# Loading the attention-mask constants as float32 and casting them to bfloat16 on chip during set-up

A Trainium2 kernel in raw Bass, reviewed for correctness before it was run.

## The reference

~~~python
import numpy as np
import jax
import jax.numpy as jnp
def _softmax(x, axis=-1):
    return jax.nn.softmax(x, axis=axis)
def _gelu(x):
    return jax.nn.gelu(x, approximate=True)
def _silu(x):
    return jax.nn.silu(x)
def _sigmoid(x):
    return jax.nn.sigmoid(x)
def _layernorm(x, axis=-1, eps=1e-05):
    m = jnp.mean(x, axis=axis, keepdims=True)
    v = jnp.var(x, axis=axis, keepdims=True)
    return (x - m) / jnp.sqrt(v + eps)
def _scatter_add(tgt, idx, src, axis=0):
    return tgt.at[idx].add(src)
def _segment_sum(src, seg, n):
    return jax.ops.segment_sum(src, seg, n)
kernel_name = 'mk_decoder_postln_d2_seqx_r8_db3805'
def setup_inputs(seed: int=0):
    np.random.seed(seed)
    _w = jnp.asarray
    def _rec_inputs():
        import jax
        import jax.numpy as jnp
        _rk = jax.random.key(seed)
        x = -0.0005207 + 1.001 * jax.random.normal(jax.random.fold_in(_rk, 1), (64, 64, 128), jnp.float32)
        _lenS = 64 - jax.random.randint(jax.random.fold_in(_rk, 7), (64,), 0, max(1, 64 // 4) + 1, jnp.int32)
        _lenS2 = 64 - jax.random.randint(jax.random.fold_in(_rk, 8), (64,), 0, max(1, 64 // 4) + 1, jnp.int32)
        _ctx_512P = jax.random.normal(jax.random.fold_in(_rk, 11), (64, 16, 64), jnp.float32)
        _ctx_512c = jax.random.dirichlet(jax.random.fold_in(_rk, 511), 0.3 * jnp.ones((16,), jnp.float32), (64, 64))
        _ctx_512t = jnp.einsum('bsk,bkd->bsd', _ctx_512c, _ctx_512P)
        _ctx_512t = _ctx_512t * jax.lax.rsqrt(jnp.mean(jnp.square(_ctx_512t)) + 1e-12) * 0.953939
        ctx_512 = 0.502058 + 0.29099 * (_ctx_512t + 0.3 * jax.random.normal(jax.random.fold_in(_rk, 611), (64, 64, 64), jnp.float32))
        itok_BxS2xS_0_7 = jax.random.randint(jax.random.fold_in(_rk, 12), (64, 64, 64), 0, 8, jnp.int32)
        return (x, ctx_512, itok_BxS2xS_0_7)
    x, ctx_512, itok_BxS2xS_0_7 = _rec_inputs()
    def _L0_attn_setup():
        import jax, jax.numpy as jnp
        import numpy as np
        D = 128
        H = 16
        key = jax.random.key(seed)
        ks = jax.random.split(key, 5)
        x = jax.random.normal(ks[0], (2, 256, D), dtype=jnp.float32)
        s = 0.02
        W_attn = jax.random.normal(ks[1], (D, 3 * D), dtype=jnp.float32) * s
        b_attn = jnp.zeros((3 * D,), dtype=jnp.float32)
        W_proj = jax.random.normal(ks[2], (D, D), dtype=jnp.float32) * s
        b_proj = jnp.zeros((D,), dtype=jnp.float32)
        return {'x': x, 'W_attn': W_attn, 'b_attn': b_attn, 'W_proj': W_proj, 'b_proj': b_proj}
    _L0_attn_all = _L0_attn_setup()
    _L0_attn_in = {k: v for k, v in _L0_attn_all.items() if k in ('W_attn', 'b_attn', 'W_proj', 'b_proj')}
    del _L0_attn_all
    def _L0_xattn_setup():
        import jax, jax.numpy as jnp
        import numpy as np
        key = jax.random.key(seed)
        k1, k2, k3, k4, k5 = jax.random.split(key, 5)
        B, K, S, E, I, D = (4, 2, 64, 8, 128, 256)
        x = jax.random.normal(k1, (B, S, I), dtype=jnp.float32)
        weights = jax.random.uniform(k2, (B, K, S), dtype=jnp.float32)
        ensembles = jax.random.randint(k3, (B, K, S), 0, E, dtype=jnp.int64)
        lim1 = float(np.sqrt(6.0 / (D + I)))
        proj_in = jax.random.uniform(k4, (E, D, I), dtype=jnp.float32, minval=-lim1, maxval=lim1)
        proj_out = jax.random.uniform(k5, (E, I, D), dtype=jnp.float32, minval=-lim1, maxval=lim1)
        return {'x': x, 'weights': weights, 'ensembles': ensembles, 'proj_in': proj_in, 'proj_out': proj_out}
    _L0_xattn_all = _L0_xattn_setup()
    _L0_xattn_in = {k: v for k, v in _L0_xattn_all.items() if k in ('proj_in', 'proj_out')}
    del _L0_xattn_all
    def _L0_ffn_setup():
        import jax, jax.numpy as jnp
        import numpy as np
        D_MODEL = 128
        N_EXPERTS = 8
        TOP_K = 2
        key = jax.random.key(seed)
        ks = jax.random.split(key, 8)
        d, e = (D_MODEL, N_EXPERTS)
        s = 1.0 / np.sqrt(d)
        return {'x': jax.random.normal(ks[0], (4, 256, d), dtype=jnp.float32), 'W_gate': jax.random.uniform(ks[1], (d, e), jnp.float32, -s, s), 'b_gate': jax.random.uniform(ks[2], (e,), jnp.float32, -s, s), 'W1': jax.random.uniform(ks[3], (e, d, d), jnp.float32, -s, s), 'b1': jax.random.uniform(ks[4], (e, d), jnp.float32, -s, s), 'W2': jax.random.uniform(ks[5], (e, d, d), jnp.float32, -s, s), 'b2': jax.random.uniform(ks[6], (e, d), jnp.float32, -s, s)}
    _L0_ffn_all = _L0_ffn_setup()
    _L0_ffn_in = {k: v for k, v in _L0_ffn_all.items() if k in ('W_gate', 'b_gate', 'W1', 'b1', 'W2', 'b2')}
    del _L0_ffn_all
    def _L1_attn_setup():
        import jax, jax.numpy as jnp
        import numpy as np
        key = jax.random.key(seed)
        x = jax.random.normal(key, (8, 512, 128), dtype=jnp.float32)
        return {'x': x}
    _L1_attn_all = _L1_attn_setup()
    _L1_attn_in = {k: v for k, v in _L1_attn_all.items() if k in ()}
    del _L1_attn_all
    def _L1_xattn_setup():
        import jax, jax.numpy as jnp
        import numpy as np
        B, LQ, LK = (8, 256, 256)
        QD, KD, VD = (128, 64, 64)
        key = jax.random.key(seed)
        ks = jax.random.split(key, 9)
        s = 0.02
        return {'query': jax.random.normal(ks[0], (B, LQ, QD), jnp.float32), 'key': jax.random.normal(ks[1], (B, LK, KD), jnp.float32), 'value': jax.random.normal(ks[2], (B, LK, VD), jnp.float32), 'Wq': jax.random.normal(ks[3], (QD, QD), jnp.float32) * s, 'bq': jnp.zeros((QD,), jnp.float32), 'Wk': jax.random.normal(ks[4], (KD, QD), jnp.float32) * s, 'bk': jnp.zeros((QD,), jnp.float32), 'Wv': jax.random.normal(ks[5], (VD, QD), jnp.float32) * s, 'bv': jnp.zeros((QD,), jnp.float32)}
    _L1_xattn_all = _L1_xattn_setup()
    _L1_xattn_in = {k: v for k, v in _L1_xattn_all.items() if k in ('Wq', 'bq', 'Wk', 'bk', 'Wv', 'bv')}
    del _L1_xattn_all
    def _L1_ffn_setup():
        import jax, jax.numpy as jnp
        import numpy as np
        N_EMBD = 128
        NUM_EXPERTS = 8
        TOP_K = 2
        D_FF = 4 * N_EMBD
        B, S = (4, 256)
        key = jax.random.key(seed)
        ks = jax.random.split(key, 7)
        scale = lambda fan_in: 1.0 / np.sqrt(fan_in)
        x = jax.random.normal(ks[0], (B, S, N_EMBD), dtype=jnp.float32)
        W_router = jax.random.normal(ks[1], (N_EMBD, NUM_EXPERTS), dtype=jnp.float32) * scale(N_EMBD)
        b_router = jnp.zeros((NUM_EXPERTS,), dtype=jnp.float32)
        W1 = jax.random.normal(ks[2], (NUM_EXPERTS, N_EMBD, D_FF), dtype=jnp.float32) * scale(N_EMBD)
        b1 = jnp.zeros((NUM_EXPERTS, D_FF), dtype=jnp.float32)
        W2 = jax.random.normal(ks[3], (NUM_EXPERTS, D_FF, N_EMBD), dtype=jnp.float32) * scale(D_FF)
        b2 = jnpp = jnp.zeros((NUM_EXPERTS, N_EMBD), dtype=jnp.float32)
        return {'x': x, 'W_router': W_router, 'b_router': b_router, 'W1': W1, 'b1': b1, 'W2': W2, 'b2': b2}
    _L1_ffn_all = _L1_ffn_setup()
    _L1_ffn_in = {k: v for k, v in _L1_ffn_all.items() if k in ('W_router', 'b_router', 'W1', 'b1', 'W2', 'b2')}
    del _L1_ffn_all
    return {'x': x, 'ctx_512': ctx_512, 'itok_BxS2xS_0_7': itok_BxS2xS_0_7, 'L0_attn_W_attn': _L0_attn_in['W_attn'], 'L0_attn_b_attn': _L0_attn_in['b_attn'], 'L0_attn_W_proj': _L0_attn_in['W_proj'], 'L0_attn_b_proj': _L0_attn_in['b_proj'], 'L0_xattn_proj_in': _L0_xattn_in['proj_in'], 'L0_xattn_proj_out': _L0_xattn_in['proj_out'], 'L0_ffn_W_gate': _L0_ffn_in['W_gate'], 'L0_ffn_b_gate': _L0_ffn_in['b_gate'], 'L0_ffn_W1': _L0_ffn_in['W1'], 'L0_ffn_b1': _L0_ffn_in['b1'], 'L0_ffn_W2': _L0_ffn_in['W2'], 'L0_ffn_b2': _L0_ffn_in['b2'], 'L1_xattn_Wq': _L1_xattn_in['Wq'], 'L1_xattn_bq': _L1_xattn_in['bq'], 'L1_xattn_Wk': _L1_xattn_in['Wk'], 'L1_xattn_bk': _L1_xattn_in['bk'], 'L1_xattn_Wv': _L1_xattn_in['Wv'], 'L1_xattn_bv': _L1_xattn_in['bv'], 'L1_ffn_W_router': _L1_ffn_in['W_router'], 'L1_ffn_b_router': _L1_ffn_in['b_router'], 'L1_ffn_W1': _L1_ffn_in['W1'], 'L1_ffn_b1': _L1_ffn_in['b1'], 'L1_ffn_W2': _L1_ffn_in['W2'], 'L1_ffn_b2': _L1_ffn_in['b2']}
def reference(x, ctx_512, itok_BxS2xS_0_7, L0_attn_W_attn, L0_attn_b_attn, L0_attn_W_proj, L0_attn_b_proj, L0_xattn_proj_in, L0_xattn_proj_out, L0_ffn_W_gate, L0_ffn_b_gate, L0_ffn_W1, L0_ffn_b1, L0_ffn_W2, L0_ffn_b2, L1_xattn_Wq, L1_xattn_bq, L1_xattn_Wk, L1_xattn_bk, L1_xattn_Wv, L1_xattn_bv, L1_ffn_W_router, L1_ffn_b_router, L1_ffn_W1, L1_ffn_b1, L1_ffn_W2, L1_ffn_b2):
    import jax
    import jax.numpy as jnp
    def _L0_attn_ref(x, W_attn, b_attn, W_proj, b_proj):
        import jax, jax.numpy as jnp
        import numpy as np
        D = 128
        H = 16
        B, S, E = x.shape
        hd = E // H
        qkv = x @ W_attn + b_attn
        q, k, v = jnp.split(qkv, 3, axis=-1)
        q = q.reshape(B, S, H, hd).transpose(0, 2, 1, 3)
        k = k.reshape(B, S, H, hd).transpose(0, 2, 1, 3)
        v = v.reshape(B, S, H, hd).transpose(0, 2, 1, 3)
        att = jnp.einsum('bhqd,bhkd->bhqk', q, k) * (1.0 / jnp.sqrt(jnp.float32(hd)))
        causal = jnp.tril(jnp.ones((S, S), dtype=bool))
        att = jnp.where(causal, att, -jnp.inf)
        att = jax.nn.softmax(att, axis=-1)
        y = jnp.einsum('bhqk,bhkd->bhqd', att, v)
        y = y.transpose(0, 2, 1, 3).reshape(B, S, E)
        return y @ W_proj + b_proj
    def _L0_xattn_ref(x, weights, ensembles, proj_in, proj_out):
        import jax, jax.numpy as jnp
        import numpy as np
        E = proj_in.shape[0]
        h = jax.nn.relu(jnp.einsum('edi,bsi->bsed', proj_in, x))
        o = jnp.einsum('eid,bsed->bsei', proj_out, h)
        onehot = jax.nn.one_hot(ensembles, E, dtype=x.dtype)
        gate = jnp.einsum('bks,bkse->bse', weights, onehot)
        return jnp.einsum('bsei,bse->bsi', o, gate)
    def _L0_ffn_ref(x, W_gate, b_gate, W1, b1, W2, b2):
        import jax, jax.numpy as jnp
        import numpy as np
        D_MODEL = 128
        N_EXPERTS = 8
        TOP_K = 2
        B, T, d = x.shape
        xf = x.reshape(-1, d)
        scores = xf @ W_gate + b_gate
        topk_val, topk_idx = jax.lax.top_k(scores, TOP_K)
        onehot = jax.nn.one_hot(topk_idx, N_EXPERTS, dtype=xf.dtype)
        w = jnp.einsum('nk,nke->ne', topk_val, onehot)
        h = jax.nn.relu(jnp.einsum('nd,edh->neh', xf, W1) + b1)
        y = jnp.einsum('neh,ehd->ned', h, W2) + b2
        out = jnp.einsum('ned,ne->nd', y, w)
        return out.reshape(B, T, d)
    def _L1_attn_ref(x):
        import jax, jax.numpy as jnp
        import numpy as np
        B, T, C = x.shape
        tril = jnp.tril(jnp.ones((T, T), dtype=jnp.float32))
        attn = jnp.where(tril == 0, -jnp.inf, jnp.zeros((T, T), dtype=jnp.float32))
        attn = jax.nn.softmax(attn, axis=-1)
        return jnp.einsum('ts,bsc->btc', attn, x)
    def _L1_xattn_ref(query, key, value, Wq, bq, Wk, bk, Wv, bv):
        import jax, jax.numpy as jnp
        import numpy as np
        B, LQ, LK = (8, 256, 256)
        QD, KD, VD = (128, 64, 64)
        q = jnp.einsum('bld,de->ble', query, Wq) + bq
        k = jnp.einsum('bld,de->ble', key, Wk) + bk
        v = jnp.einsum('bld,de->ble', value, Wv) + bv
        scores = jnp.einsum('bqe,bke->bqk', q, k)
        attn = jax.nn.softmax(scores, axis=-1)
        out = jnp.einsum('bqk,bke->bqe', attn, v)
        return out
    def _L1_ffn_ref(x, W_router, b_router, W1, b1, W2, b2):
        import jax, jax.numpy as jnp
        import numpy as np
        N_EMBD = 128
        NUM_EXPERTS = 8
        TOP_K = 2
        D_FF = 4 * N_EMBD
        B, S = (4, 256)
        Bv, Sv, D = x.shape
        flat_x = x.reshape(-1, D)
        T = flat_x.shape[0]
        logits = flat_x @ W_router + b_router
        top_vals, top_idx = jax.lax.top_k(logits, TOP_K)
        neg_inf = jnp.full_like(logits, -jnp.inf)
        sparse_logits = neg_inf.at[jnp.arange(T)[:, None], top_idx].set(top_vals)
        router_weights = jax.nn.softmax(sparse_logits, axis=-1)
        final_output = jnp.zeros_like(flat_x)
        for e in range(NUM_EXPERTS):
            expert_mask = jnp.any(top_idx == e, axis=-1)
            h = jax.nn.relu(flat_x @ W1[e] + b1[e])
            y = h @ W2[e] + b2[e]
            w = router_weights[:, e] * expert_mask.astype(x.dtype)
            final_output = final_output + y * w[:, None]
        return final_output.reshape(Bv, Sv, D)
    x = _layernorm(x + _L0_attn_ref(x, L0_attn_W_attn, L0_attn_b_attn, L0_attn_W_proj, L0_attn_b_proj), axis=-1)
    x = _layernorm(x + _L0_xattn_ref(x, ctx_512, itok_BxS2xS_0_7, L0_xattn_proj_in, L0_xattn_proj_out), axis=-1)
    x = _layernorm(x + _L0_ffn_ref(x, L0_ffn_W_gate, L0_ffn_b_gate, L0_ffn_W1, L0_ffn_b1, L0_ffn_W2, L0_ffn_b2), axis=-1)
    x = _layernorm(x + _L1_attn_ref(x), axis=-1)
    x = _layernorm(x + _L1_xattn_ref(x, ctx_512, ctx_512, L1_xattn_Wq, L1_xattn_bq, L1_xattn_Wk, L1_xattn_bk, L1_xattn_Wv, L1_xattn_bv), axis=-1)
    x = _layernorm(x + _L1_ffn_ref(x, L1_ffn_W_router, L1_ffn_b_router, L1_ffn_W1, L1_ffn_b1, L1_ffn_W2, L1_ffn_b2), axis=-1)
    return x
_drawn_inputs = setup_inputs
def setup_inputs(seed=0):
    import zlib
    import numpy as np
    out = dict(_drawn_inputs(seed))
    spreads = {'L0_attn_b_attn': (0.0, 0.1),
     'L0_attn_b_proj': (0.0, 0.1),
     'L1_xattn_bq': (0.0, 0.8),
     'L1_xattn_bk': (0.0, 0.8),
     'L1_xattn_bv': (0.0, 0.1),
     'L1_ffn_b_router': (0.0, 0.1),
     'L1_ffn_b1': (0.0, 0.1),
     'L1_ffn_b2': (0.0, 0.1)}
    factors = {'L1_xattn_Wq': 5.546, 'L1_xattn_Wk': 4.942}
    for name, (base, spread) in spreads.items():
        noise = np.random.default_rng([zlib.crc32(name.encode()), seed]).standard_normal(out[name].shape)
        drawn = base * np.exp(spread * noise) if base else spread * noise
        out[name] = jnp.asarray(drawn.astype(out[name].dtype))
    for name, factor in factors.items():
        out[name] = (out[name] * factor).astype(out[name].dtype)
    return out
~~~

## The kernel before

This version passed the check below.

Parts that the change does not touch are left out, as marked.

~~~python
from contextlib import ExitStack
import concourse.bass as bass
from concourse import mybir
F32 = mybir.dt.float32
F32R = mybir.dt.float32r
BF16 = mybir.dt.bfloat16
I32 = mybir.dt.int32
U32 = mybir.dt.uint32
ALU = mybir.AluOpType
ACT = mybir.ActivationFunctionType
AX = mybir.AxisListType
P = 128
D = 128
S = 64
TILES = 4
G = TILES * P
SEQS = G // S
STREAMS = 2
H = 16
HD = D // H
PAIRS = H // 2
E = 8
CD = 64
VW = 4 * HD + 2
LIGHT = 4
EPS = 1e-5
LNS = 6
CHUNKS = {2: 2, 3: 1, 6: 4}
ATT_SCALE = float(HD) ** -0.5
CLEARED = 1 + 2 * STREAMS
CONSTS_IN = 32
ATT_PACK = [("ident", P, P), ("parity", P, 2), ("pair_mask", P, PAIRS), ("vmask", P, D), ("outmask", P, 2),
            ("mean_w", P, P), ("iota", P, E), ("eps", P, 1), ("w_attn", P, 3 * D),
            ("b_attn", P, 3), ("w_proj", P, D), ("b_proj", 1, D), ("w_xk", CD, D), ("b_xk", P, 1), ("w_xv", CD, D)]
FFN_PACK = [("w_xq", P, D), ("b_xq", P, 1), ("b_xv", P, D)] + [
    x for st in (3, 6) for x in ((f"b_in{st}", P, E * CHUNKS[st]), (f"b_out{st}", E, D),
                                 (f"w_gate{st}", P, E), (f"b_gate{st}", P, E))]
MASK_PACK = [("identb", P, P), ("causal", P, PAIRS * S)]
def width(columns):
    return sum(n for _, _, n in columns)
PIECE = 512
PIECES = sum(CHUNKS.values()) * E * P // PIECE
SPLIT_EARLY = (CHUNKS[2] + CHUNKS[3]) * E * P // PIECE
def piece_at(k):
    a = k * PIECE
    for st, n in CHUNKS.items():
        if a < n * E * P:
            return st, a
        a -= n * E * P
SPLIT = (0, 1, 4)
WHOLE = (1, 3, 4)
EXP_LN_SET = "natural_log_exp_and_others"
def norm(s, n):
    turn = [("ln_turn", s, n)] if n in SPLIT + WHOLE else []
    return [("ln_stats", s, n), ("ln_scale", s, n)] + turn + ([("ln_split", s, n)] if n in SPLIT else [])
def attention(s):
    out = [("att_in", s), ("ctx_in", s), ("att_qk", s), ("att_v", s), ("ctx_kv", s)]
    out += [("att_keys", s, 0), ("att_keys", s, 1)]
    for b in range(SEQS + 2):
        if b < SEQS:
            out.append(("att_scores", s, b))
        if b in (2, 4):
            out.append(("att_keys", s, b // 2 + 1))
        if 1 <= b <= SEQS:
            out.append(("att_turn", s, b - 1))
        if b >= 2:
            out.append(("att_values", s, b - 2))
        if b == SEQS // 2 + 2:
            out.append(("att_join", s, 0))
# ... lines 70 to 109 left out
LIGHT_USES = {"att_in": 1, "att_qk": 2, "att_v": 2, "ctx_in": 2, "ctx_kv": 2, "att_scores": 1, "att_turn": 1,
              "att_values": 1, "att_join": 1, "att_out": 1, "ln_turn": 1, "router": 1, "gateT": 1, "biases": 1,
              "cummean": 1, "x_q": 1, "x_scores": 1, "x_turn": 1, "x_values": 2}
LINKS = {"att_scores": 1, "att_values": 2, "ln_stats": 2, "ln_scale": 3, ("router", 3): 5, ("router", 6): 8,
# ... lines 114 to 140 left out
def decoder(nc, t):
# ... lines 142 to 148 left out
    with ExitStack() as ctx:
        def sb(name, shape, dt=F32):
            return ctx.enter_context(nc.sbuf_tensor(name, shape, dt))
        def sem(name):
            return ctx.enter_context(nc.semaphore(name))
        def sems(name, n):
            return [sem(f"{name}{i}") for i in range(n)]
        def cut(tile, columns):
            out, at = {}, 0
            for name, rows, n in columns:
                out[name] = tile[0:rows, at:at + n]
                at += n
            return out
        att_pack = sb("att_pack", [P, width(ATT_PACK)])
        ffn_pack = sb("ffn_pack", [P, width(FFN_PACK)])
        mask_pack = sb("mask_pack", [P, width(MASK_PACK)], BF16)
        small = cut(att_pack, ATT_PACK) | cut(ffn_pack, FFN_PACK) | cut(mask_pack, MASK_PACK)
        ident, parity, pair_mask, vmask, outmask = (small[k] for k in ("ident", "parity", "pair_mask", "vmask", "outmask"))
        mean_w, iota, eps = (small[k] for k in ("mean_w", "iota", "eps"))
        w_attn, b_attn, w_proj, b_proj = (small[k] for k in ("w_attn", "b_attn", "w_proj", "b_proj"))
        w_xq, b_xq, w_xk, b_xk, w_xv, b_xv = (small[k] for k in ("w_xq", "b_xq", "w_xk", "b_xk", "w_xv", "b_xv"))
        identb, causal = small["identb"], small["causal"]
        b_in, b_out, w_gate, b_gate = ({st: small[f"{k}{st}"] for st in (3, 6)}
                                       for k in ("b_in", "b_out", "w_gate", "b_gate"))
# ... lines 173 to 190 left out
        gate2 = each("gate2", [P, TILES, E])
        xkT = each("xkT", [P, G])
        xv = each("xv", [P, TILES, D + 2])
        probs2 = each("probs2", [P, TILES, P])
        stats = each("stats", [P, TILES, 6])
        meanvar = each("meanvar", [P, TILES, 2])
        var_eps = each("var_eps", [P, TILES])
        ln_var = each("ln_var", [P, TILES])
        rough = each("rough", [P, TILES])
        newton = each("newton", [P, 2, TILES])
        rstd = each("rstd", [P, TILES])
        q_m = sb("q_m", [P, SEQS, 2, S])
        kT = sb("kT", [P, SEQS, S])
        k_x = sb("k_x", [P, 2, 2, PAIRS, S])
        v_x = sb("v_x", [P, SEQS, TILES, VW])
        row_max = sb("row_max", [P, 2, PAIRS])
        shifted = sb("shifted", [P, 2, PAIRS, S])
        probs = shifted[:].rearrange("p r a k -> p r (a k)")
        probsT = sb("probsT", [P, 2, TILES, P])
        inv_sum = sb("inv_sum", [P, TILES, 2])
        inv_mask = sb("inv_mask", [P, PAIRS, 2])
        heads = sb("heads", [P, SEQS, D])
        x_twice = sb("x_twice", [P, SEQS, 2, S])
        headsT = x_twice[:].rearrange("p b a q -> p (b a q)").rearrange("p (a b q) -> p a b q", a=2, b=SEQS)
        tok_f = [a[:].bitcast(F32) for a in tok_i]
        ctxT = sb("ctxT", [CD, G])
        gate_src = sb("gate_src", [P, 2, TILES * S])
        picked = sb("picked", [P, E, TILES * S])
        hidden = sb("hidden", [P, 2, max(CHUNKS.values()), G])
        logits = sb("logits", [P, TILES, E])
        top = sb("top", [P, TILES, 8])
        top_at = sb("top_at", [P, TILES, 8], U32)
        top_atf = sb("top_atf", [P, TILES, 2])
        top_w = sb("top_w", [P, TILES, 2])
        gap = sb("gap", [P, TILES])
        gap_exp = sb("gap_exp", [P, TILES])
        exp_1 = sb("exp_1", [P, TILES])
        idle = sb("idle", [P, 1])
        idle_pool = sb("idle_pool", [P, 1])
        hit = sb("hit", [P, TILES, 2, E])
        gateT = ctxT[0:E].rearrange("p (t q) -> p t q", t=TILES)
        xqT = heads[:, 0:SEQS // 2].rearrange("p b d -> p (b d)")
        max2 = sb("max2", [P, TILES])
        shifted2 = q_m[:, 0:2].rearrange("p b a q -> p (b a) q")
        probs2T = heads[:, SEQS // 2:SEQS]
        inv2 = sb("inv2", [P, TILES])
        light = ctx.enter_context(nc.psum_tensor("light", [P, LIGHT, 512], F32))
        hid = ctx.enter_context(nc.psum_tensor("hid", [P, 2, 512], F32))
        mix = ctx.enter_context(nc.psum_tensor("mix", [P, 2, 512], F32))
        consts_in = sem("consts_in")
        small_in = sem("small_in")
        w_raw_in = sems("w_raw_in", 2)
        w_out_in = {st: sem(f"w_out_in{st}") for st in CHUNKS}
        w_hi_done = sem("w_hi_done")
        w_lo_done = sem("w_lo_done")
        x_stored = sems("x_stored", STREAMS)
        x_hi_done = sems("x_hi_done", STREAMS)
        ln_var_done = sems("ln_var_done", STREAMS)
        is_e_done = sem("is_e_done")
        x_in = sems("x_in", STREAMS)
        ctx_in = sems("ctx_in", STREAMS)
        x_out = sems("x_out", STREAMS)
        light_full = sems("light_full", LIGHT)
        light_done = sems("light_done", LIGHT)
        hid_full = sems("hid_full", 2)
        hid_done = sems("hid_done", 2)
        mix_full = sems("mix_full", 2)
        mix_done = sems("mix_done", 2)
        cleared = sem("cleared")
        ones_set = sem("ones_set")
        act_set_up = sem("act_set_up")
        bias_full = sem("bias_full")
        bias_done = sem("bias_done")
        biased = sems("biased", STREAMS)
        k_x_done = sem("k_x_done")
# ... lines 266 to 323 left out
        def _(pool):
# ... lines 325 to 329 left out
            for pl in range(2):
                rows = slice(S * pl, S * pl + S)
                pool.memset(v_x[rows, :, :, 4 * HD + pl], 1.0).then_inc(ones_set, 1)
                pool.wait_ge(ones_set, pl + 1)
            pool.wait_ge(consts_in, CONSTS_IN)
            def run(at):
                def read_out(step, more=0):
                    u = at.first("light", step) + more
                    pool.wait_ge(light_done[u % LIGHT], at.count("light", u, LIGHT) + 1)
                def full(step):
                    u = at.first("light", step)
                    pool.wait_ge(light_full[u % LIGHT], at.count("light", u, LIGHT) + 1)
                for step, ahead in at.part.steps:
                    kind, s = step[:2]
                    if kind == "att_in":
                        full(step)
                        pool.wait_ge(bias_done, 1)
                        pool.tensor_tensor(xin[s][:], xin[s][:],
                                           att_bias[:].unsqueeze(1).to_broadcast([P, TILES, D]),
                                           ALU.add).then_inc(biased[s], 1)
                    elif kind == "ctx_in":
                        read_out(step)
                        pool.tensor_tensor(idle_pool[:], eps, eps, ALU.mult)
                        for e in range(E):
                            pool.tensor_scalar(picked[:, e], gate_src[:, 1], float(e), None,
                                               ALU.is_equal).then_inc(is_e_done, 1)
                            pool.wait_ge(is_e_done, at.nth(ahead, E * STREAMS, s * E + e + 1))
                            pool.tensor_tensor(picked[:, e], picked[:, e], gate_src[:, 0],
                                               ALU.mult).then_inc(picked_done, 1)
                    elif kind == "ln_turn" and step[2] == 3:
                        full(step)
                        pool.tensor_tensor(x[s][:], x[s][:], b_xv.unsqueeze(1).to_broadcast([P, TILES, D]),
                                           ALU.add).then_inc(biased[s], 1)
            run(head.at(0))
            with pool.Fori(0, passes - 1) as it:
                run(body.at(it))
            run(tail.at(passes - 1))
        @block.scalar
        def _(act):
            act.preload_act_table_set(EXP_LN_SET)
            act.dma_start(att_pack[:], t["att_pack"]).then_inc(consts_in, 16)
            act.dma_start(mask_pack[:], t["mask_pack"]).then_inc(consts_in, 16)
            for st in CHUNKS:
                if st == 3:
                    act.dma_start(ffn_pack[:], t["ffn_pack"]).then_inc(small_in, 16)
                act.dma_start(w_out[st][:], t[f"w_out{st}"]).then_inc(w_out_in[st], 16)
            act.wait_ge(consts_in, CONSTS_IN)
            for par in range(2):
                act.activation(bq_masked[:, par:par + 1], b_attn[:, 0:1], ACT.Identity,
                               scale=parity[:, par:par + 1]).then_inc(act_set_up, 1)
            act.wait_ge(act_set_up, 2)
            act.wait_ge(cleared, CLEARED)
            act.wait_ge(bias_full, 1)
            act.activation(att_bias[:], hid[:, 1, 0:D], ACT.Copy).then_inc(bias_done, 1)
            act.wait_ge(bias_done, 1)
            def run(at):
                def full(u):
                    act.wait_ge(light_full[u % LIGHT], at.count("light", u, LIGHT) + 1)
                def read_out(u):
                    act.wait_ge(light_done[u % LIGHT], at.count("light", u, LIGHT) + 1)
                def bank(u):
                    return light[:, u % LIGHT]
                for step, ahead in at.part.steps:
                    kind, s = step[:2]
                    u = at.first("light", step)
                    seqs = lambda a: a.rearrange("p (b q) -> p b q", b=SEQS)
                    tiles = lambda a: a.rearrange("p (t q) -> p t q", t=TILES)
                    if kind == "w_split":
                        k = step[2]
                        act.wait_ge(w_raw_in[k % 2], 16 * (k // 2) + 16)
                        act.activation(piece(w_hi, k), w_raw[:, k % 2], ACT.Copy).then_inc(w_hi_done, 1)
                    if kind == "att_in":
                        full(u)
                        act.activation(xT[s][:], bank(u), ACT.Copy)
                        for a in range(2):
                            ins = act.activation(x_twice[:, :, a], seqs(bank(u)), ACT.Copy)
                        ins.then_inc(light_done[u % LIGHT], 1)
                    elif kind == "att_qk":
                        full(u)
                        act.wait_ge(scores_read, at.nth(ahead, STREAMS * SEQS, s * SEQS))
                        for par in range(2):
                            ins = act.activation(q_m[:, :, par], seqs(bank(u)), ACT.Identity,
                                                 bias=bq_masked[:, par:par + 1], scale=parity[:, par:par + 1])
                        ins.then_inc(light_done[u % LIGHT], 1)
                        full(u + 1)
                        act.wait_ge(k_x_done, at.nth(ahead, STREAMS * SEQS // 2, s * SEQS // 2))
                        act.activation(kT[:], seqs(bank(u + 1)), ACT.Identity,
                                       bias=b_attn[:, 1:2]).then_inc(light_done[(u + 1) % LIGHT], 1)
                    elif kind == "ctx_in":
                        full(u + 1)
                        act.activation(ctxT[:], bank(u + 1)[0:CD], ACT.Copy).then_inc(light_done[(u + 1) % LIGHT], 1)
                    elif kind == "ctx_kv":
                        full(u)
# ... lines 423 to 425 left out
                        act.activation(xv[s][:, :, 0:D], tiles(bank(u + 1)),
                                       ACT.Copy).then_inc(light_done[(u + 1) % LIGHT], 1)
                    elif kind == "att_scores":
                        r = step[2] % 2
# ... lines 430 to 432 left out
                    elif kind == "att_turn":
                        full(u)
                        act.activation(probsT[:, step[2] % 2], tiles(bank(u)), ACT.Copy).then_inc(light_done[u % LIGHT], 1)
                    elif kind == "att_join":
                        full(u)
                        j = step[2]
                        act.activation(headsT[:, :, 4 * j:4 * j + 4].rearrange("p a b q -> p b a q"),
                                       bank(u).rearrange("p (b a q) -> p b a q", b=4, a=2),
                                       ACT.Copy).then_inc(light_done[u % LIGHT], 1)
                    elif kind == "ln_stats":
                        n = step[2] + 1
# ... lines 444 to 447 left out
                    elif kind == "ln_turn":
                        full(u)
                        if step[2] in WHOLE:
                            ins = act.activation(xT[s][:], bank(u), ACT.Copy)
                        if step[2] in SPLIT:
                            act.activation(x_hi[s][:], bank(u), ACT.Copy).then_inc(x_hi_done[s], 1)
                        else:
                            ins.then_inc(light_done[u % LIGHT], 1)
# ... lines 456 to 470 left out
                    elif kind == "gateT":
                        full(u)
                        act.activation(gateT, tiles(bank(u)[0:E]), ACT.Copy).then_inc(light_done[u % LIGHT], 1)
                    elif kind == "x_q":
                        full(u)
# ... lines 476 to 482 left out
                    elif kind == "x_turn":
                        full(u)
                        act.activation(probs2T, tiles(bank(u)), ACT.Copy).then_inc(light_done[u % LIGHT], 1)
            act.wait_ge(small_in, 16)
            run(head.at(0))
# ... lines 488 to 492 left out
        def _(dve):
            dve.wait_ge(consts_in, CONSTS_IN)
            dve.wait_ge(cleared, CLEARED)
            dve.wait_ge(ones_set, 2)
            dve.wait_ge(small_in, 16)
            def run(at):
# ... lines 499 to 513 left out
                for step, ahead in at.part.steps:
# ... lines 515 to 522 left out
                    elif kind == "att_keys":
# ... lines 524 to 527 left out
                        dve.wait_ge(scores_read, at.nth(ahead, STREAMS * SEQS, s * SEQS + max(0, 2 * n - 2)))
                        for j in range(PAIRS):
                            ins = dve.tensor_scalar(k_x[:, n % 2, :, j, :], kT[:, 2 * n:2 * n + 2], pair_mask[:, j:j + 1],
                                                    None, ALU.mult)
# ... lines 532 to 544 left out
                    elif kind == "gates":
                        dve.wait_ge(picked_done, at.nth(ahead, E * STREAMS, (s + 1) * E))
                        dve.tensor_reduce(gate2[s][:].rearrange("p t e -> p e t"),
                                          picked[:].rearrange("p e (t k) -> p e t k", t=TILES), AX.X,
                                          ALU.add).then_inc(gate2_done, 1)
                        dve.wait_ge(gate2_done, at.nth(ahead, STREAMS, s + 1))
                    elif kind == "att_scores":
                        r = step[2] % 2
                        n = (s * SEQS + step[2]) // 2
                        sc = full(u).rearrange("p (a k) -> p a k", a=PAIRS)
                        link(dve.tensor_reduce(row_max[:, r], sc, AX.X, ALU.max))
                        dve.wait_ge(exp_done[r], at.nth(ahead, SEQS * STREAMS // 2, n))
                        dve.tensor_tensor(shifted[:, r], sc,
                                          row_max[:, r].unsqueeze(2).to_broadcast([P, PAIRS, S]),
                                          ALU.subtract).then_inc(light_done[u % LIGHT], 1)
                    elif kind == "att_values":
                        o = tiles(full(u)[:, 0:TILES * VW])
                        link(dve.reciprocal(inv_sum[:], o[:, :, 4 * HD:4 * HD + 2]))
                        link(dve.tensor_tensor(inv_mask[:],
                                               inv_sum[:].rearrange("p t a -> p (t a)").unsqueeze(2).to_broadcast([P, PAIRS, 2]),
                                               outmask.unsqueeze(1).to_broadcast([P, PAIRS, 2]), ALU.mult))
                        dve.tensor_tensor(heads[:, step[2]].rearrange("p (t c d) -> p t c d", t=TILES, d=HD),
                                          o[:, :, 0:4 * HD].rearrange("p t (c d) -> p t c d", d=HD),
# ... lines 568 to 641 left out
                            weights = top_w[:]
                        link(dve.tensor_tensor(hit[:], iota.unsqueeze(1).unsqueeze(1).to_broadcast([P, TILES, 2, E]),
                                               top_atf[:].unsqueeze(3).to_broadcast([P, TILES, 2, E]), ALU.is_equal))
                        link(dve.tensor_tensor(hit[:], hit[:], weights.unsqueeze(3).to_broadcast([P, TILES, 2, E]),
                                               ALU.mult))
                        dve.tensor_tensor(gate[s][:], hit[:, :, 0], hit[:, :, 1], ALU.add).then_inc(gate_done[s], 1)
                    elif kind == "biases":
                        y = full(u)
                        link_bank(u, dve.tensor_tensor(flat(z[s][:]), y, flat(x[s][:]), ALU.add))
                    elif kind == "x_scores":
                        sc = tiles(full(u)[:, 0:TILES * S])
                        link(dve.tensor_reduce(max2[:], sc, AX.X, ALU.max))
                        dve.tensor_tensor(shifted2, sc, max2[:].unsqueeze(2).to_broadcast([P, TILES, S]),
                                          ALU.subtract).then_inc(light_done[u % LIGHT], 1)
                    elif kind == "x_values":
                        dve.wait_ge(biased[s], at.nth(ahead, 2, 2))
                        for half in range(2):
                            o = full(u + half)[:, 0:2 * (D + 2)].rearrange("p (t c) -> p t c", t=2)
                            link(dve.reciprocal(inv2[:, 2 * half:2 * half + 2], o[:, :, D]))
                            for i in range(2):
                                n = 2 * half + i
                                ins = dve.scalar_tensor_tensor(out=z[s][:, n], in0=o[:, i, 0:D], scalar=inv2[:, n:n + 1],
                                                               in1=x[s][:, n], op0=ALU.mult, op1=ALU.add)
                            link_bank(u + half, ins)
                assert linked[0] == at.part.total["link"]
            run(head.at(0))
            with dve.Fori(0, passes - 1) as it:
                run(body.at(it))
            run(tail.at(passes - 1))
        @block.tensor
        def _(pe):
            pe.wait_ge(consts_in, CONSTS_IN)
            pe.matmul(hid[:, 1, 0:D], b_attn[:, 2:3].to_broadcast([P, P]), w_proj, start=True, stop=False)
            pe.matmul(hid[:, 1, 0:D], outmask[0:1, 0:1].to_broadcast([1, P]), b_proj, start=False, stop=True).then_inc(bias_full, 1)
            pe.wait_ge(bias_done, 1)
            pe.wait_ge(cleared, CLEARED)
            pe.wait_ge(ones_set, 2)
            pe.wait_ge(act_set_up, 2)
            def run(at):
                taken = [-1]
                def take(u):
                    pe.wait_ge(light_done[u % LIGHT], at.count("light", u, LIGHT))
                    taken[0] = u
                    return light[:, u % LIGHT]
                def read_out(step, more=0):
                    u = at.first("light", step) + more
                    if u + LIGHT > taken[0]:
                        pe.wait_ge(light_done[u % LIGHT], at.count("light", u, LIGHT) + 1)
                for step, ahead in at.part.steps:
                    kind, s = step[:2]
                    u = at.first("light", step)
                    b = step[2] if len(step) > 2 else None
                    if kind == "att_in":
                        bank = take(u)
                        pe.wait_ge(x_in[s], at.nth(ahead, 16, 16))
                        for i in range(TILES):
                            ins = pe.transpose(bank[:, i * P:(i + 1) * P], xin[s][:, i], ident)
                        ins.then_inc(light_full[u % LIGHT], 1)
                    elif kind == "att_qk":
                        for j in range(2):
                            bank = take(u + j)
                            read_out(("att_in", s))
                            pe.matmul(bank, w_attn[:, j * D:(j + 1) * D], xT[s][:], start=True,
                                      stop=True).then_inc(light_full[(u + j) % LIGHT], 1)
                    elif kind == "att_v":
                        for half in range(2):
                            bank = take(u + half)
                            for i in range(4):
                                ins = pe.matmul(bank[:, i * D:(i + 1) * D],
                                                x_twice[:, 4 * half + i].rearrange("p a q -> p (a q)"),
                                                w_attn[:, 2 * D:3 * D], start=True, stop=True)
                            ins.then_inc(light_full[(u + half) % LIGHT], 1)
                    elif kind == "ctx_in":
                        bank = take(u)
                        pe.wait_ge(ctx_in[s], at.nth(ahead, 48, 48))
                        pe.wait_ge(tok_done, at.nth(ahead, STREAMS, s + 1))
                        take(u + 1)
                        pe.matmul(bank[:, 0:2], identb, identb[:, 0:2], start=True, stop=True)
                        for j, src in enumerate((ctx_k[s], tok_f[s])):
                            for i in range(TILES):
                                ins = pe.transpose(bank[:, j * TILES * S + i * S:j * TILES * S + (i + 1) * S],
                                                   src[:, 2 * i:2 * i + 2].rearrange("p b c -> p (b c)"),
                                                   ident[0:CD, 0:CD])
                        ins.then_inc(light_full[u % LIGHT], 1)
                        bank = light[:, (u + 1) % LIGHT]
                        for i in range(TILES):
                            ins = pe.transpose(bank[0:CD, i * P:(i + 1) * P], ctx_l[s][:, i], ident)
                        ins.then_inc(light_full[(u + 1) % LIGHT], 1)
                    elif kind == "ctx_kv":
# ... lines 731 to 738 left out
                    elif kind == "att_scores":
# ... lines 740 to 744 left out
                        pe.matmul(bank, q_m[:, b].rearrange("p a q -> p (a q)"), k_x[:, b // 2 % 2, b % 2].rearrange("p a k -> p (a k)"),
                                  start=True, stop=False).then_inc(scores_read, 1)
                        pe.matmul(bank, identb, causal, start=False, stop=True).then_inc(light_full[u % LIGHT], 1)
                    elif kind == "att_turn":
                        bank = take(u)
                        pe.wait_ge(exp_done[b % 2], at.nth(ahead, SEQS * STREAMS // 2, (s * SEQS + b) // 2 + 1))
                        for i in range(TILES):
                            ins = pe.transpose(bank[:, i * P:(i + 1) * P], probs[:, b % 2, i * P:(i + 1) * P], ident)
                        ins.then_inc(light_full[u % LIGHT], 1)
                    elif kind == "att_values":
# ... lines 755 to 763 left out
                    elif kind == "att_join":
                        bank = take(u)
                        read_out(("att_values", s, 4 * b + 3))
                        for i in range(4):
                            ins = pe.transpose(bank[:, i * P:(i + 1) * P], heads[:, 4 * b + i], ident)
                        ins.then_inc(light_full[u % LIGHT], 1)
                    elif kind == "att_out":
# ... lines 771 to 779 left out
                    elif kind == "ln_turn":
                        bank = take(u)
                        pe.wait_ge(x_done[s], at.nth(ahead, LNS, b + 1))
                        for i in range(TILES):
                            ins = pe.transpose(bank[:, i * P:(i + 1) * P], x[s][:, i], ident)
                        ins.then_inc(light_full[u % LIGHT], 1)
                    elif kind == "up":
# ... lines 787 to 823 left out
                    elif kind == "gateT":
                        bank = take(u)
                        pe.wait_ge(gate_done[s], at.nth(ahead, 2, {3: 1, 6: 2}[b]))
                        for i in range(TILES):
                            ins = pe.transpose(bank[0:E, i * P:(i + 1) * P], gate[s][:, i], ident)
                        ins.then_inc(light_full[u % LIGHT], 1)
                    elif kind == "biases":
# ... lines 831 to 839 left out
                                  stop=True).then_inc(light_full[u % LIGHT], 1)
                    elif kind == "x_q":
                        bank = take(u)
                        read_out(("ln_turn", s, 3))
                        pe.matmul(bank, w_xq, xT[s][:], start=True, stop=True).then_inc(light_full[u % LIGHT], 1)
                    elif kind == "x_scores":
                        bank = take(u)
                        read_out(("x_q", s))
                        read_out(("ctx_kv", s))
                        for i in range(TILES):
                            for hb in range(2):
                                cols = slice(i * P + hb * S, i * P + hb * S + S)
                                ins = pe.matmul(bank[hb * S:hb * S + S, i * S:(i + 1) * S], xqT[:, cols],
                                                xkT[s][:, cols], start=True, stop=True)
                        ins.then_inc(light_full[u % LIGHT], 1)
                    elif kind == "x_turn":
                        bank = take(u)
                        pe.wait_ge(probs2_done, at.nth(ahead, 2 * STREAMS, 2 * (s + 1)))
                        for i in range(TILES):
                            ins = pe.transpose(bank[:, i * P:(i + 1) * P], probs2[s][:, i], ident)
                        ins.then_inc(light_full[u % LIGHT], 1)
                    elif kind == "x_values":
                        for half in range(2):
                            bank = take(u + half)
                            if half == 0:
                                read_out(("x_turn", s))
                                read_out(("ctx_kv", s), 1)
                            for i in range(2):
                                n = 2 * half + i
                                ins = pe.matmul(bank[:, i * (D + 2):(i + 1) * (D + 2)], probs2T[:, n], xv[s][:, n],
                                                start=True, stop=True)
                            ins.then_inc(light_full[(u + half) % LIGHT], 1)
            run(head.at(0))
            with pe.Fori(0, passes - 1) as it:
                run(body.at(it))
            run(tail.at(passes - 1))
def constants():
    import ml_dtypes
    import numpy as np
    p = np.arange(P)
    head = p // HD
    k = np.arange(S)
    causal = np.where(k[None, :] > (p % S)[:, None], -1e30, 0.0)
    row, col = p[:, None], p[None, :]
    same_seq = (row // S) == (col // S)
    f = lambda a: np.ascontiguousarray(a, np.float32)
    return {
        "ident": f(np.eye(P)), "identb": np.eye(P).astype(ml_dtypes.bfloat16),
        "causal": np.tile(causal, (1, PAIRS)).astype(ml_dtypes.bfloat16),
        "parity": f((head % 2)[:, None] == np.arange(2)), "pair_mask": f((head // 2)[:, None] == np.arange(PAIRS)),
        "vmask": f((head // 2 % 2)[None, :] == (p // S)[:, None]), "outmask": f((p // S)[:, None] == np.arange(2)),
        "mean_w": f(np.where(same_seq & (row <= col), 1.0 / (col % S + 1), 0.0)),
        "iota": f(np.tile(np.arange(E), (P, 1))), "eps": f(np.full((P, 1), EPS)),
    }
def layouts(i):
    import numpy as np
    c = np.ascontiguousarray
    def second(w):
        return c(w.reshape(E, -1, P, D).transpose(2, 0, 1, 3))
    return {
        "x": i["x"], "ctx_512": i["ctx_512"], "tok": i["itok_BxS2xS_0_7"],
        "w_attn": i["L0_attn_W_attn"], "b_attn": c(i["L0_attn_b_attn"].reshape(3, D).T),
        "w_proj": i["L0_attn_W_proj"], "b_proj": i["L0_attn_b_proj"].reshape(1, D),
        "w_in2": c(i["L0_xattn_proj_in"].transpose(2, 0, 1)), "w_out2": second(i["L0_xattn_proj_out"].transpose(0, 2, 1)),
        "w_in3": c(i["L0_ffn_W1"].transpose(1, 0, 2)), "w_out3": second(i["L0_ffn_W2"]),
        "b_in3": c(i["L0_ffn_b1"].T), "b_out3": i["L0_ffn_b2"],
        "w_gate3": i["L0_ffn_W_gate"], "b_gate3": c(np.tile(i["L0_ffn_b_gate"], (P, 1))),
        "w_xq": i["L1_xattn_Wq"], "b_xq": i["L1_xattn_bq"].reshape(D, 1), "w_xk": i["L1_xattn_Wk"],
        "b_xk": i["L1_xattn_bk"].reshape(D, 1), "w_xv": i["L1_xattn_Wv"], "b_xv": c(np.tile(i["L1_xattn_bv"], (P, 1))),
        "w_in6": c(i["L1_ffn_W1"].transpose(1, 0, 2)), "w_out6": second(i["L1_ffn_W2"]),
        "b_in6": c(i["L1_ffn_b1"].reshape(E, CHUNKS[6], P).transpose(2, 0, 1).reshape(P, -1)), "b_out6": i["L1_ffn_b2"],
        "w_gate6": i["L1_ffn_W_router"], "b_gate6": c(np.tile(i["L1_ffn_b_router"], (P, 1))),
    }
def pack(columns):
    import numpy as np
    out = np.zeros((P, sum(n for _, n in columns)), columns[0][0].dtype)
    at = 0
    for a, n in columns:
        out[:a.shape[0], at:at + n] = a
        at += n
    return out
def kernel(**inputs):
    import numpy as np
    import concourse.bacc as bacc
    from concourse import mybir as _mybir
    from concourse.bass_utils import run_bass_kernel_spmd
    nc = bacc.Bacc("TRN2", target_bir_lowering=False, num_devices=1)
    parts = layouts({k: np.asarray(v) for k, v in inputs.items()}) | constants()
    packs = {"att_pack": ATT_PACK, "ffn_pack": FFN_PACK, "mask_pack": MASK_PACK}
    packed = {k: pack([(parts.pop(name), n) for name, _, n in columns]) for k, columns in packs.items()}
    arrays = {k: np.ascontiguousarray(v) for k, v in (parts | packed).items()}
    handles = {k: nc.dram_tensor(f"in_{k}", a.shape, _mybir.dt.from_np(a.dtype), kind="ExternalInput").ap()
               for k, a in arrays.items()}
    handles["out"] = nc.dram_tensor("out_dram", arrays["x"].shape, _mybir.dt.float32, kind="ExternalOutput").ap()
# ... lines 934 to 937 left out
~~~

## The change

The host used to build the bfloat16 identity and causal mask with ml_dtypes. Now every constant leaves the host as float32. The mask pack is loaded into the front of the `picked` scratch, which has no use yet at set-up, and one ScalarE Copy casts it into the bfloat16 `mask_pack` tile. TensorE waits for a third increment of `act_set_up` before it enters its steps, so it never reads the masks before the cast, and no SBUF is added.

~~~diff
--- before.py
+++ after.py
@@ -28,8 +28,9 @@
 CHUNKS = {2: 2, 3: 1, 6: 4}
 ATT_SCALE = float(HD) ** -0.5
 CLEARED = 1 + 2 * STREAMS
 CONSTS_IN = 32
+ACT_SET_UP = 3
 ATT_PACK = [("ident", P, P), ("parity", P, 2), ("pair_mask", P, PAIRS), ("vmask", P, D), ("outmask", P, 2),
             ("mean_w", P, P), ("iota", P, E), ("eps", P, 1), ("w_attn", P, 3 * D),
             ("b_attn", P, 3), ("w_proj", P, D), ("b_proj", 1, D), ("w_xk", CD, D), ("b_xk", P, 1), ("w_xv", CD, D)]
 FFN_PACK = [("w_xq", P, D), ("b_xq", P, 1), ("b_xv", P, D)] + [
@@ -224,8 +225,9 @@
         top_w = sb("top_w", [P, TILES, 2])
         gap = sb("gap", [P, TILES])
         gap_exp = sb("gap_exp", [P, TILES])
         exp_1 = sb("exp_1", [P, TILES])
+        mask_f32 = picked[:].rearrange("p e c -> p (e c)")[:, 0:width(MASK_PACK)]
         idle = sb("idle", [P, 1])
         idle_pool = sb("idle_pool", [P, 1])
         hit = sb("hit", [P, TILES, 2, E])
         gateT = ctxT[0:E].rearrange("p (t q) -> p t q", t=TILES)
@@ -367,18 +369,19 @@
         @block.scalar
         def _(act):
             act.preload_act_table_set(EXP_LN_SET)
             act.dma_start(att_pack[:], t["att_pack"]).then_inc(consts_in, 16)
-            act.dma_start(mask_pack[:], t["mask_pack"]).then_inc(consts_in, 16)
+            act.dma_start(mask_f32, t["mask_pack"]).then_inc(consts_in, 16)
             for st in CHUNKS:
                 if st == 3:
                     act.dma_start(ffn_pack[:], t["ffn_pack"]).then_inc(small_in, 16)
                 act.dma_start(w_out[st][:], t[f"w_out{st}"]).then_inc(w_out_in[st], 16)
             act.wait_ge(consts_in, CONSTS_IN)
             for par in range(2):
                 act.activation(bq_masked[:, par:par + 1], b_attn[:, 0:1], ACT.Identity,
                                scale=parity[:, par:par + 1]).then_inc(act_set_up, 1)
-            act.wait_ge(act_set_up, 2)
+            act.activation(mask_pack[:], mask_f32, ACT.Copy).then_inc(act_set_up, 1)
+            act.wait_ge(act_set_up, ACT_SET_UP)
             act.wait_ge(cleared, CLEARED)
             act.wait_ge(bias_full, 1)
             act.activation(att_bias[:], hid[:, 1, 0:D], ACT.Copy).then_inc(bias_done, 1)
             act.wait_ge(bias_done, 1)
@@ -675,9 +678,9 @@
             pe.matmul(hid[:, 1, 0:D], outmask[0:1, 0:1].to_broadcast([1, P]), b_proj, start=False, stop=True).then_inc(bias_full, 1)
             pe.wait_ge(bias_done, 1)
             pe.wait_ge(cleared, CLEARED)
             pe.wait_ge(ones_set, 2)
-            pe.wait_ge(act_set_up, 2)
+            pe.wait_ge(act_set_up, ACT_SET_UP)
             def run(at):
                 taken = [-1]
                 def take(u):
                     pe.wait_ge(light_done[u % LIGHT], at.count("light", u, LIGHT))
@@ -873,9 +876,8 @@
             with pe.Fori(0, passes - 1) as it:
                 run(body.at(it))
             run(tail.at(passes - 1))
 def constants():
-    import ml_dtypes
     import numpy as np
     p = np.arange(P)
     head = p // HD
     k = np.arange(S)
@@ -883,10 +885,9 @@
     row, col = p[:, None], p[None, :]
     same_seq = (row // S) == (col // S)
     f = lambda a: np.ascontiguousarray(a, np.float32)
     return {
-        "ident": f(np.eye(P)), "identb": np.eye(P).astype(ml_dtypes.bfloat16),
-        "causal": np.tile(causal, (1, PAIRS)).astype(ml_dtypes.bfloat16),
+        "ident": f(np.eye(P)), "identb": f(np.eye(P)), "causal": f(np.tile(causal, (1, PAIRS))),
         "parity": f((head % 2)[:, None] == np.arange(2)), "pair_mask": f((head // 2)[:, None] == np.arange(PAIRS)),
         "vmask": f((head // 2 % 2)[None, :] == (p // S)[:, None]), "outmask": f((p // S)[:, None] == np.arange(2)),
         "mean_w": f(np.where(same_seq & (row <= col), 1.0 / (col % S + 1), 0.0)),
         "iota": f(np.tile(np.arange(E), (P, 1))), "eps": f(np.full((P, 1), EPS)),
~~~

## The check

The check is the build for the chip, then a run in the instruction-level simulator with its race detector on. The run must end, and the outputs must be finite and agree with the reference within bounds. The ways it can end:

A. it passes
B. a data race: two accesses to the same memory (SBUF, PSUM or DRAM) that nothing orders, a PSUM bank conflict among them
C. a semaphore race: a wait that different increments can meet, or an increment or clear that is not ordered with a wait and can change what the wait sees
D. deadlock or hang: instructions wait on each other for ever, whether the build finds the cycle, the simulator stops, or the run times out
E. NaN or inf turns up in an output or on the way
F. wrong values: finite, but they differ from the reference by more than the check allows
G. a read of memory that was never written or still holds another tile's data, or an access out of bounds
H. the build refuses the kernel: no space, an operand or instruction that the hardware rules do not allow, or a check of the builder such as low-precision accumulation
I. the chip stops the program with an error

## The review, before the run

**Borrowed scratch, the riskiest part.** `mask_f32` is the first 640 columns of `picked` (128 + 8·64). `picked` has 8·256 = 2048 float32 columns, so the view stays inside it and keeps a contiguous row.

The staging bytes see three accesses: the DMA writes them, ScalarE reads them in the Copy, and GpSimd overwrites them at its first `ctx_in`.
- DMA to Copy is ordered by `act.wait_ge(consts_in, CONSTS_IN)`. Two DMAs add 16 each, and 32 is the whole count, so partial completions of the two cannot satisfy it early.
- Copy to GpSimd's first `ALU.is_equal` write has no direct wait, so the chain must be followed. GpSimd does `read_out(step)` on the first light bank of `ctx_in`. The transposes into that bank come from TensorE inside `run`, after `pe.wait_ge(act_set_up, ACT_SET_UP)`. The third increment rides on the Copy itself. The order is therefore Copy, `act_set_up` = 3, transposes, `light_full`, read-out, `light_done`, GpSimd.
- GpSimd's own `consts_in` wait also covers the DMA write.
- VectorE reads `picked` only in `gates`, after `picked_done`.

No other alias of `picked` appears in the visible declarations. `gateT` sits on `ctxT`, `xqT` and `probs2T` on `heads`, and `shifted2` on `q_m`. The set-up memsets that are shown touch `v_x`. Some set-up lines are not shown; a clear of `picked` or an early weight buffer laid over it would break this. `picked` is fully written before `gates` reads it, so it needs no clear.

**Readers of `mask_pack`.** The visible readers of `identb` and `causal` are TensorE's `pe.matmul(bank[:, 0:2], identb, identb[:, 0:2], ...)` in `ctx_in` and `pe.matmul(bank, identb, causal, ...)` in `att_scores`. Both lie in `run`, behind the new wait. The two bias matmuls before it read only `att_pack` slices: `b_attn`, `w_proj`, `outmask`, `b_proj`. A wait left at 2 would have let TensorE read unwritten masks, but both visible waits moved to 3.

**Semaphore counts.** `act_set_up` receives 1 + 1 from the `bq_masked` pair and 1 from the Copy. All come from ScalarE in program order, once, outside the loop. Waiting for 3 means all of them, so no other mix of increments can meet it.

**Deadlock.** TensorE issues the bias matmuls and waits for `bias_done`. ScalarE waits for its own three increments, `cleared` and `bias_full`, then raises `bias_done`. ScalarE's set-up needs nothing behind TensorE's `act_set_up` wait, so there is no cycle.

**Dtypes and shapes.** `pack` takes its dtype from the first column, now float32, so the DRAM handle is float32 [128, 640]. The destination view is also float32 [128, 640], so the ScalarE-queue DMA does not cast. The Trainium skill's page "DMA: Bandwidth & Descriptors" allows casts only from GpSimd; leaving the DMA aimed at the bfloat16 tile would have broken that. The Copy is [128, 640] to [128, 640] with no accumulator, into SBUF, so the rule on narrow PSUM writes does not apply. Removing the `ml_dtypes` import affects only `constants`, where it was local.

**Numerics.** 0 and 1 are exact in bfloat16. -1e30 is in range and rounds to a finite value whose exact size does not matter after the exponential. Copy is a filler function present in every table set according to the skill's page "ScalarE: Activation LUTs", so the preloaded set serves it.

**Space and PSUM.** No tile is added, and no PSUM access changes.

**Least trusted place.** The reuse of `picked` deserves the least trust, because its release is implied through TensorE and the light banks instead of being stated by a GpSimd wait. The chain closes in the code shown.

A 93%, B 3%, C 0.5%, D 0.5%, E 0.5%, F 0.5%, G 1%, H 1%, I 0%.

Forecast: A.

## The result

The version passed the check.

## Which parts matter

Each of these was run through the same check:

- the change without its part at lines 371 to 371 (from `act.dma_start(mask_pack[:], t["mask_pack"]).then_inc(consts_in, 16)`) of the kernel before: was refused by the build ("ValueError: only gpsimd can initiate dmas that cast (dtypes that differ, or float32r to float32r), but attempted to cast in_=AP(tensor=DRamTensorHandle(name='in_mask_pack', shape=VecI64([128, 640]), dtype=dt.float32, base_partition=0, manual_sbuf_range=None, manual_base_name=None, donated_from=None), offset=0, ap=[[640, 128], [1, 640]], const_val=None, runtime_checks=(), dep_tracking_offset=None) to out=AP(tensor=SBTensorHandle(name='mask_pack', shape=VecI64([128, 640]), dtype=dt.bfloat16, base_partition=0, manual_sbuf_range=None, manual_base_name=None, ")
- the change without its part at lines 380 to 380 (from `act.wait_ge(act_set_up, 2)`) of the kernel before: deadlocked ("DeadlockException: Deadlock detected! / simulate(): machine quiescent with 18 timeline(s) still parked — deadlock: /   core 0 I-1620: parked on SemWait { wait: SyncWait { sync_type: semaphore, id: 123, ant_name: Some("light_full1"), wait_mode: sem_ge_imm, wait_value: Some(1), wait_reg: None }, receive_overhead_ns: 7 }")
- the change without its part at lines 679 to 679 (from `pe.wait_ge(act_set_up, 2)`) of the kernel before: passed the check

## Why

The version holds because each visible access to the staging bytes and to `mask_pack` is ordered by a completed semaphore count, mostly along more than one path.

**Load into the borrowed scratch.** `mask_f32` takes the first 128 + 8·64 = 640 of the 2048 float32 columns of `picked`. The loads of `att_pack` and of the masks each raise `consts_in` by 16. `act.wait_ge(consts_in, CONSTS_IN)` asks for all 32 before the Copy reads.

On the ScalarE queue, the destination had to change with the host dtype. With the old `act.dma_start(mask_pack[:], t["mask_pack"])` kept, the source is float32 and the tile bfloat16. The build then refused it: "only gpsimd can initiate dmas that cast". The ScalarE Copy does the cast instead.

**Copy before the masks are read.** TensorE reads `identb` and `causal` inside `run`. Two waits stand before that:
- `pe.wait_ge(act_set_up, ACT_SET_UP)` asks for the Copy directly.
- `pe.wait_ge(bias_done, 1)` stands earlier in TensorE's code. `bias_done` rises with ScalarE's `att_bias` Copy, which comes after ScalarE's own `act.wait_ge(act_set_up, ACT_SET_UP)`.

The run that left TensorE's wait at 2 passed, in keeping with the second path being enough. TensorE's higher count is therefore redundant while ScalarE waits for 3.

**Copy before `picked` is overwritten.** GpSimd's first visible write to `picked` is in `ctx_in`. `attention` lists `("att_in", s)` before `("ctx_in", s)`, and GpSimd's `att_in` does `pool.wait_ge(bias_done, 1)`. That wait alone places the mask Copy before the `ALU.is_equal` writes. A path through TensorE is visible too: GpSimd's `att_in` first does `full(step)`, and TensorE raises that `light_full` after its wait for 3. The review's path through the read-out of the first bank of `ctx_in` rests on a `light_done` increment that is in lines left out.

**Count of three.** Two increments come from the `bq_masked` pair and one from the Copy. Without the part at line 380, the Copy and ScalarE's new wait both go, so `act_set_up` stops at 2.

In code order, TensorE's wait for 3 stands before its `run`. Every visible increment of `light_full` stands inside that `run`, after the wait. The waits on `light_full` stand in the other engines' steps. TensorE thus waits for an increment that no instruction makes, and the engines whose steps wait on `light_full` wait for TensorE. The message shows one of 18 parked timelines, on `light_full1`. TensorE's own parked wait is inferred from the counts.

**No cycle in the full change.** The second of TensorE's two bias matmuls raises `bias_full` before TensorE's first wait on ScalarE. ScalarE's three increments need only `consts_in`.

**Numbers.** 0 and 1 are exact in bfloat16. The mask value -1e30 stays finite and far below any score, so its rounding does not matter.

**What is not settled.** The line-380 part bundles the Copy with the higher wait, so that run does not show what ScalarE's wait alone does. Keeping the Copy with ScalarE's wait at 2 and TensorE's at 3 is not run. Both waits at 2 with the Copy kept is not run either; that would leave no visible wait asking for the Copy's increment.

## On a chip

No chip run is shown. The load's ordering should carry over, since the Trainium skill's page "DMA: Bandwidth & Descriptors" says that a load's data has landed once its full semaphore count has arrived, and the code waits for all 32. ScalarE's rounding of -1e30 to bfloat16 on the chip is shown nowhere, though any finite result of that size would serve.

## The review in hindsight

The forecast was right. The deciding step was following the third increment from the Copy to every visible reader of `mask_pack` and to the first visible overwrite of `picked`. The build's refusal also confirmed its point that a load aimed at the bfloat16 tile would be a cast from the wrong queue.

One statement is wrong: "A wait left at 2 would have let TensorE read unwritten masks, but both visible waits moved to 3." The run with TensorE's wait left at 2 passed. The review assumed that this wait was the only order between the Copy and TensorE. Yet `pe.wait_ge(bias_done, 1)` stands three lines earlier, and ScalarE raises `bias_done` only after its own wait for 3. The review quoted this handshake under deadlock and did not use it for ordering.

The same omission shows in "Copy to GpSimd's first `ALU.is_equal` write has no direct wait, so the chain must be followed" and in the least trusted place. GpSimd's `att_in`, listed before `ctx_in`, has `pool.wait_ge(bias_done, 1)`. That gives a shorter order that needs neither TensorE nor the light banks. The conclusion stood, but "The chain closes in the code shown" claims too much: the increment of `light_done` for the first bank of `ctx_in` is in lines left out.

## What to carry to other kernels

When a constant's host dtype changes, compare the dtypes at both ends of its load: a load from the ScalarE queue that casts is refused by the build, and staging plus a compute Copy avoids it. When a wait's count is raised, find the instruction that makes the extra increment, since a wait without it deadlocked here. Before calling one wait indispensable, follow the other semaphores the same engine has already waited on; here an earlier handshake was in place, and the run without the higher count passed.
